# A change to a kernel

A Trainium2 kernel in raw Bass. Each change is traced through the code before it is run; then its result is given, and at the end why.

## The inputs

From the reference program:

~~~python
kernel_name = 'mk_adaln_attn_ffn_d1_seqx_r8_65ba74'
~~~

The reference program's inputs, by name, type and shape:

~~~text
x: float32 [4, 256, 256]
fside_BxSxS_0: float32 [4, 256, 256]
cond_512: float32 [4, 64]
L0_cond_w: float32 [256]
L0_cond_u: float32 [256]
L0_attn_Wq: float32 [256, 2048]
L0_attn_Wk: float32 [256, 512]
L0_attn_Wv: float32 [256, 512]
L0_attn_Wg: float32 [2048, 4]
L0_attn_Wd: float32 [512, 4]
L0_attn_Wo: float32 [2048, 256]
L0_cond2_w: float32 [256]
L0_cond2_u: float32 [256]
L0_ffn_gate_weight: float32 [64, 256]
L0_ffn_gate_up_weights: float32 [64, 256, 192]
L0_ffn_down_weights: float32 [64, 96, 256]
~~~

## The kernel

This version passes the check below. Parts that the changes do not touch are left out, as marked.

~~~python
from contextlib import ExitStack
import numpy as np
import concourse.bass as bass
from concourse import mybir
ALU = mybir.AluOpType
ACT = mybir.ActivationFunctionType
AX = mybir.AxisListType
F32 = mybir.dt.float32
F32R = mybir.dt.float32r
U32 = mybir.dt.uint32
I32 = mybir.dt.int32
SP_ENGINE = mybir.EngineType.SP
PE_ENGINE = mybir.EngineType.PE
ACT_ENGINE = mybir.EngineType.Activation
DVE_ENGINE = mybir.EngineType.DVE
P = 128
KIB = 1024
SLAB = 219 * KIB + 512
BIG = float(2.0 ** 100)
FLT_MIN = float(np.finfo(np.float32).tiny)
FLT_BIG = 3.0e38
EXP_CAP = 30.0
SIG_CAP = 88.0
BANK = 512
def adaln_attn_ffn(nc, x_t, side_t, cond, wu_t, wq_l, wk_l, wv_l, wq_t, wv_t, wgd_l, wo_l, gw_t, experts, out):
    _, NB, CC, T = side_t.shape
    C = CC * P
    NT = NB * T
    NTB = NT // P
    TB = T // P
    HD = P
    H = wq_l.shape[2] // HD
    KV = wk_l.shape[2] // HD
    G = H // KV
    NE = gw_t.shape[2]
    EW = experts.shape[2]
    I2 = (EW - C) // CC
    I = I2 // 2
    TD = cond.shape[1]
    TOPK = 8
    SCALE = float(HD) ** -0.5
    NU = NB * KV
    RW = C + 4
    CAP = NT
    HALF = NT // 2
    R = P // 2
    MORE = P
    NMORE = CAP // R - 1
    NROW = 10
    NCOPY = 4
    LOADS = 16
    PER = NE // LOADS
    NOUT = 6
    NPAIR = NT * TOPK
    assert C == 256 and T == 256 and G == 4 and NTB == 8 and TOPK == 8
    assert NE + (NT * TOPK - NE) // R <= NE + MORE and NE % (2 * LOADS) == 0
    bias_d = nc.dram_tensor("bias_rows", [NB, KV, T], F32, kind="Internal").ap()
    empty_d = nc.dram_tensor("empty_rows", [NB, KV, T], F32, kind="Internal").ap()
    slot_d = nc.dram_tensor("slot_rows", [NE * CAP, RW], F32, kind="Internal").ap()
    pair_d = nc.dram_tensor("pair_rows", [NPAIR, C], F32, kind="Internal").ap()
    with ExitStack() as ctx:
        slab_base = [0]
        slab = ctx.enter_context(nc.sbuf_tensor("slab", [P, SLAB // 4], F32))
        base = nc.sbuf_base - SLAB
        def at(name, shape, off, dt=F32):
            return nc.alloc_sbuf_tensor_at(name, shape, dt, offset=base + off)
        def sem(name):
            return ctx.enter_context(nc.semaphore(name))
        ps = ctx.enter_context(nc.psum_tensor("ps", [P, 8, BANK], F32))
        o = 0
        def take(n):
            nonlocal o
            r = o
            o += n
            return r
# ... lines 76 to 81 left out
        def tiny(name, shape):
            n = int(np.prod(shape[1:])) * 4
            t = at(name, shape, so[0])
            so[0] += (n + 31) // 32 * 32
            assert so[0] <= small + 2 * KIB + 256
            return t
# ... lines 88 to 181 left out
        before = at("before", [P, 3, NE], row_off)
# ... lines 183 to 231 left out
        cond_in = sem("cond_in")
        cond_exp = sem("cond_exp")
        cond_uv = sem("cond_uv")
        cond_scan = sem("cond_scan")
        cond_sum = sem("cond_sum")
        h_full, h_hi, h_lo = sem("h_full"), sem("h_hi"), sem("h_lo")
        proj_done, proj_hi, proj_lo = sem("proj_done"), sem("proj_hi"), sem("proj_lo")
        gate_exp = sem("gate_exp")
        bias_ready = sem("bias_ready")
        empty_ready = sem("empty_ready")
        rows_stored = sem("rows_stored")
        bm_loaded = [sem("bm_loaded0"), sem("bm_loaded1")]
        em_loaded = [sem("em_loaded0"), sem("em_loaded1")]
        bm_ready = sem("bm_ready")
        scores, logits, exps, recips, norms = (sem(n) for n in ("scores", "logits", "exps", "recips", "norms"))
        pt_done, pt_copied = sem("pt_done"), sem("pt_copied")
        ot_done, ot_copied = sem("ot_done"), sem("ot_copied")
        out_done, x_added = sem("out_done"), sem("x_added")
        zeroed = sem("zeroed")
        sig2_ready, h2_full = sem("sig2_ready"), sem("h2_full")
        rt_logits, rt_shift, rt_exp, rt_pick, rt_comb = (
            sem(n) for n in ("rt_logits", "rt_shift", "rt_exp", "rt_pick", "rt_comb"))
        tri_zero, consts_ready, pad_set, ids_set = sem("tri_zero"), sem("consts_ready"), sem("pad_set"), sem("ids_set")
        h2_turned, x2_turned, rows_x, x2_copied = (sem(n) for n in ("h2_turned", "x2_turned", "rows_x", "x2_copied"))
        pos_done, rows_w, counted, cols_ready, cols_turned, rows_ready = (
            sem(n) for n in ("pos_done", "rows_w", "counted", "cols_ready", "cols_turned", "rows_ready"))
        sent = [sem("sent0"), sem("sent1")]
        last_sent = [sem(f"last_sent{j}") for j in range(TOPK)]
        cols_read = sem("cols_read")
        key_made = sem("key_made")
        wts_ld = [sem(f"wts_ld{i}") for i in range(LOADS)]
        rows_ld = [sem(f"rows_ld{i}") for i in range(NROW)]
        gu_copied, dn_copied = sem("gu_copied"), sem("dn_copied")
        xt_done, xt_copied, gu_done, silu_done, act_ready, at_done, at_copied, dn_done, out_copied, dest_ready = (
            sem(n) for n in ("xt_done", "xt_copied", "gu_done", "silu_done", "act_ready", "at_done", "at_copied", "dn_done",
                             "out_copied", "dest_ready"))
        scattered = [sem(f"scattered{i}") for i in range(NOUT)]
        pe_folded, y_copied = sem("pe_folded"), sem("y_copied")
        summed, y_ready, stored = sem("summed"), sem("y_ready"), sem("stored")
        def round_projs(u):
            b, n = divmod(u, KV)
            r = [("Q", u + 2, i) for i in range(2)] if u + 2 < NU else []
            if b + 1 < NB:
                r += ([("G", b + 1, 0), ("V", b + 1, 0)], [("B", b + 1, 0), ("V", b + 1, 1)], [("K", b + 1, 0)], [("K", b + 1, 1)])[n]
            return r
        first_projs = [("G", 0, 0), ("K", 0, 0), ("K", 0, 1), ("B", 0, 0), ("Q", 0, 0), ("Q", 0, 1),
                       ("V", 0, 0), ("V", 0, 1), ("Q", 1, 0), ("Q", 1, 1)]
        order = {}
        for j in first_projs + [j for u in range(NU) for j in round_projs(u)]:
            order[j] = len(order)
        jobs = [(0, 0), (0, 1), (0, 2), (1, 0), (0, 3), (1, 1), (1, 2), (1, 3)]
        job_no = {j: i for i, j in enumerate(jobs)}
        PARTS = 5
        round_jobs = [(c, b, part) for c, b in jobs[2:] for part in range(PARTS)]
        def round_parts(u):
            return round_jobs[2 * u:2 * u + 1], round_jobs[2 * u + 1:2 * u + 2]
        routed_from = (4, 9, 12)
        block_round = (6, 7, 11, 12, 13, 14)
        def routed(u, step):
            return [b for b, r in enumerate(routed_from) if r + step == u]
        QUICK = NB - 2
        quick_block = lambda t: t // TB == QUICK
        def routed_quick(u, step):
            return [b for b in routed(u, step) if b == QUICK]
        def routed_slow(u, step):
            return [b for b in routed(u, step) if b != QUICK]
        def sent_in(u):
            return [t for t, r in enumerate(block_round) if r == u]
        turned_bank = (5, 6, 4)
        turn_bank = lambda t: 4 if t == NTB - 1 else 3
        sent_ahead = lambda t: 16 * TOPK * (t // 2)
        LAST = (NTB - 2, NTB - 1)
        row_buf = lambda t: 2 if t == NTB - 1 else t % 2
        last_bank = (2, 5)
        HELD = NE - TOPK
        FIXED, EXTRA = NE // 2, MORE // 2
        SEQ = list(range(HELD // 2)) + list(range(FIXED, FIXED + EXTRA)) + list(range(HELD // 2, FIXED))
        NDBL = len(SEQ)
        pair_ld = [[wts_ld[2 * r + h] for h in range(2)] for r in range(TOPK)]
        wts_landing = 16 * (PER // 2)
        pair_landing = wts_landing + 16
        GROUPS = [[d] for d in range(TOPK // 2)] + [[d, d + 1] for d in range(TOPK // 2, NDBL, 2)]
        NG = len(GROUPS)
        group_of = {d: g for g, ds in enumerate(GROUPS) for d in ds}
        FIRST_EXTRA = SEQ.index(FIXED)
        LAST_EXTRA = FIRST_EXTRA + EXTRA - 1
        ROUNDS = [[g] for g in range(TOPK // 2)] + [[g, g + 1] for g in range(TOPK // 2, NG, 2)]
        NR = len(ROUNDS)
        TABLE_AT = 5
        IDLE = (5, 2, 3, 2)
        AHEAD = 8
        late_two = free_scored + 7
        def two_kept(i):
            return wts[:, 2 * i * EW:2 * (i + 1) * EW].rearrange("p (e n) -> p e n", e=2)
        def two_experts(i):
            return experts[2 * i:2 * i + 2].rearrange("e p n -> p e n")
        def out_rows(d):
            return eout_first[:, d] if d < 3 else eout[:, d % NOUT]
        block = ctx.enter_context(nc.Block())
        HB = NTB // 2
        @block.sync
        def _(sp):
            by_batch = lambda a, b: a[:, :, b * T:(b + 1) * T]
            sp.dma_start(by_batch(vT, 0), side_t[:, 0]).then_inc(ld_side[0], 16)
            sp.dma_start(wu[:], wu_t).then_inc(ld_wu, 16)
            sp.dma_start(cond_b[:], cond.rearrange("(o b) d -> o (b d)", o=1).to_broadcast([P, NB * TD])).then_inc(ld_cond, 16)
            sp.dma_start(wgd_sb[:], wgd_l).then_inc(ld_wgd, 16)
            for i in range(KV):
                sp.dma_start(wT[:, i * G:(i + 1) * G], wq_t[:, i * G:(i + 1) * G]).then_inc(ld_wtq[i], 16)
            sp.dma_start(wvT[:], wv_t).then_inc(ld_wvt, 16)
            sp.dma_start(xT[:], x_t).then_inc(ld_x, 16)
            sp.dma_start(wq_raw[:], wq_l).then_inc(ld_wq, 16)
            sp.dma_start(wk[:], wk_l).then_inc(ld_wk, 16)
            sp.dma_start(wv[:], wv_l).then_inc(ld_wv, 16)
            sp.dma_start(by_batch(vT, 1), side_t[:, 1]).then_inc(ld_side[1], 16)
            for b in range(2, NB):
                sp.dma_start(by_batch(vT, b), side_t[:, b]).then_inc(ld_side[b], 16)
            sp.dma_start(gwT[:], gw_t).then_inc(ld_gw, 16)
            sp.dma_start(wo_sb[:], wo_l).then_inc(ld_wo, 16)
            for b in range(NB):
                sp.wait_ge(proj_hi, order[("B", b, 0)] + 1)
                sp.dma_start(bias_d[b].rearrange("n (t p) -> (n t) p", p=P), brow[:]).then_inc(rows_stored, 16)
                sp.wait_ge(empty_ready, b + 1)
                sp.dma_start(empty_d[b].rearrange("n (t p) -> (n t) p", p=P), erow[:]).then_inc(rows_stored, 16)
                sp.wait_ge(rows_stored, 32 * (b + 1))
                if b >= 2:
                    sp.wait_ge(logits, 3 * KV * (b - 1))
                    sp.wait_ge(ot_done, 2 * KV * (b - 1))
                else:
                    sp.wait_ge(gate_mix, 1)
                row = lambda d, n: d[b:b + 1, :, 0:n].to_broadcast([P, KV, n])
                sp.dma_start(bm1[b % 2][:], row(bias_d, T)).then_inc(bm_loaded[b % 2], 16)
                sp.dma_start(bm0[b % 2][:], row(bias_d, P)).then_inc(bm_loaded[b % 2], 16)
                if b < 2:
                    sp.wait_ge(wq_lo, KV - 1 + b)
                sp.dma_start(emp[b % 2][:].bitcast(F32), row(empty_d, P)).then_inc(em_loaded[b % 2], 16)
                if b == 0:
                    sp.wait_ge(zeroed, 1)
                    first_rows = slot_d.rearrange("(e r) c -> r e c", e=NE)[0:R]
                    sp.dma_start(first_rows, zero[0:R].unsqueeze(1).to_broadcast([R, NE, RW])).then_inc(zeroed, 16)
            def load_two(i):
                sp.dma_start(two_kept(i), two_experts(i)).then_inc(wts_ld[2 * i // PER], 16)
            def load_rows(d, first):
                if d >= NROW:
                    sp.wait_ge(dest_ready, group_of[d - NROW] + 1)
                for h in range(2):
                    sp.dma_start(xrow[d % NROW][h * R:(h + 1) * R], slot_d[first[h], :]).then_inc(rows_ld[d % NROW], 16)
            sp.wait_ge(proj_done, len(order))
            for i in range(free_projected):
                load_two(i)
            sp.wait_ge(scores, 3 * NU)
            for i in range(free_projected, free_scored):
                load_two(i)
            sp.wait_ge(h2_full, NB)
            sp.wait_ge(out_done, NB + TB)
            for i in range(free_scored, late_two):
                load_two(i)
            for i in range(2):
                sp.wait_ge(sent[i], sent_ahead(LAST[i]))
            base_of = {}
            for d in range(NDBL):
                if d < TOPK // 2:
                    sp.wait_ge(last_sent[2 * d], 16 * len(LAST))
                    sp.wait_ge(last_sent[2 * d + 1], 16 * len(LAST))
                if d == 3:
                    sp.wait_ge(x2_turned, NTB // 2)
                j = SEQ[d]
                if j < FIXED:
                    load_rows(d, [slice((2 * j + h) * CAP, (2 * j + h) * CAP + R) for h in range(2)])
                else:
                    m = j - FIXED
                    if m == 0:
                        sp.wait_ge(rows_ready, 1)
                    if m % AHEAD == 0:
                        _, r16 = nc.values_load_multi_w_load_instructions(
                            t_rows[0:1, 2 * m:2 * (m + AHEAD)], engines=[SP_ENGINE], min_val=0, max_val=NE * CAP - R,
                            skip_runtime_bounds_check_because="each is 0 or an expert's base plus at most its row count less one tile")
                        for k in range(AHEAD):
                            base_of[m + k] = r16[2 * k:2 * k + 2]
                    load_rows(d, [bass.ds(r, R) for r in base_of[m]])
            sp.wait_ge(dn_done, group_of[LAST_EXTRA] + 1)
            for r in range(TOPK):
                last = NDBL - TOPK // 2 + r // 2
                if r % 2 == 0:
                    for i in range(NOUT) if r == 0 else [last % NOUT]:
                        sp.wait_ge(scattered[i], 16 * len(range(i, last + 1, NOUT)))
                k = TOPK - 1 - r
                for h in range(2):
# ... lines 420 to 430 left out
        def _(pool):
# ... lines 432 to 437 left out
            def f32(a):
                return a.bitcast(F32)
            def cond_products(job):
                n = job_no[job]
                b = job[1]
                pool.wait_ge(cond_exp, n + 1)
                nc.gpsimd.tensor_tensor(eukv[:], euk[:], vT[:, :, b * T:(b + 1) * T], ALU.mult).then_inc(cond_uv, 1)
            def cond_sums(job):
                n = job_no[job]
                pool.wait_ge(cond_scan, n + 1)
                pool.wait_ge(cond_uv, n + 1)
                nc.gpsimd.tensor_tensor(df[:], df[:], euk[:], ALU.add).then_inc(cond_sum, 1)
                nc.gpsimd.tensor_tensor(nf[:], nf[:], eukv[:], ALU.add).then_inc(cond_sum, 1)
            def masks(b):
                pool.wait_ge(bm_loaded[b % 2], 32 * (b // 2 + 1))
                for m in (bm0[b % 2][:], bm1[b % 2][:, :, P:T]):
                    nc.gpsimd.affine_select(out=m, in_=m, compare_op=ALU.is_ge, fill=BIG, base=0,
                                            pattern=[[0, KV], [-1, P]], channel_multiplier=1).then_inc(bm_ready, 1)
            def number_rows(t):
                r = rows[t % 2]
                if sent_ahead(t):
                    pool.wait_ge(sent[t % 2], sent_ahead(t))
                nc.gpsimd.iota(r[:, :, C + 1], pattern=[[NT, TOPK]], base=t, channel_multiplier=NTB,
                               allow_small_or_imprecise_dtypes=True).then_inc(ids_set, 1)
                pool.wait_ge(ids_set, t + 1)
                pool.wait_ge(rows_x, t + 1)
# ... lines 464 to 473 left out
            def send_rows(t, picks):
                r = rows[t % 2]
                for k in picks:
                    pool.wait_ge(rows_w, t * TOPK + k + 1)
                    nc.gpsimd.indirect_dma_start(
                        out=slot_d, out_offset=bass.IndirectOffsetOnAxis(ap=pair_slot[:, t, k:k + 1], axis=0),
                        in_=r[:, k, :], in_offset=None).then_inc(sent[t % 2], 16)
            def wq_low(n):
                pool.wait_ge(wq_hi, n + 1)
                w = slice(n * G * HD, (n + 1) * G * HD)
                nc.gpsimd.tensor_tensor(wql[:, :, w], wq_raw[:, :, w], f32(wqh[:, :, w]), ALU.subtract).then_inc(wq_lo, 1)
# ... lines 485 to 497 left out
            for u in range(NU):
                b, n = divmod(u, KV)
                for slot in round_parts(u):
                    for c, jb, part in slot:
                        if part == 0:
                            cond_products((c, jb))
                        if part == 2:
# ... lines 505 to 508 left out
                            cond_sums((c, jb))
                if n == 1 and b + 1 < NB:
                    masks(b + 1)
                if u == KV:
# ... lines 513 to 556 left out
        def _(act):
            seq = [0]
            def link(ins):
                seq[0] += 1
                ins.then_inc(act_seq, 1)
                act.wait_ge(act_seq, seq[0])
# ... lines 563 to 592 left out
            def cond_exps(job):
                act.wait_ge(cond_in, job_no[job] + 1)
                nc.scalar.activation(ek[:], ek[:], ACT.Exp)
                nc.scalar.activation(euk[:], euk[:], ACT.Exp).then_inc(cond_exp, 1)
            def h_hi_part(b):
                act.wait_ge(h_full, b + 1)
                copy(hh[:, b % 2], hf[:, b % 2]).then_inc(h_hi, 1)
            def normalise(u):
                act.wait_ge(recips, u + 1)
                for lg, c in ((lg0, 0), (lg1, G)):
                    for h in range(G):
                        t = lg[u % 2][:, h, :]
                        ins = copy(t, t, rinv[:, u % 2, c + h:c + h + 1])
                    ins.then_inc(norms, 1)
# ... lines 607 to 616 left out
            def load_table(func, i):
                nc.scalar.activation(scrap[:, i:i + 1], tf[:, 0:1], func)
            def route_sig(b):
                act.wait_ge(x_added, b + 1)
                act.wait_ge(cond_uv, job_no[(1, b)] + 1)
                act.wait_ge(cond_scan, job_no[(1, b)] + 1)
                s_ = slice(b * T, (b + 1) * T)
                nc.scalar.activation(vT[:, :, s_], xT[:, :, s_], ACT.Sigmoid).then_inc(sig2_ready, 1)
            def sig_block(i):
                act.wait_ge(x_added, NB + i)
                act.wait_ge(cond_uv, job_no[(1, NB - 1)] + 1)
                act.wait_ge(cond_scan, job_no[(1, NB - 1)] + 1)
                s_ = slice(LAST[i] * P, (LAST[i] + 1) * P)
                nc.scalar.activation(vT[:, :, s_], xT[:, :, s_], ACT.Sigmoid).then_inc(sig2_ready, 1)
            def route_exp(b):
                act.wait_ge(rt_shift, b + (TB if b == NB - 1 else 1))
                nc.scalar.activation(rl[:], rl[:], ACT.Exp).then_inc(rt_exp, 1)
            def fill_rows(t):
                act.wait_ge(pad_set, 2)
                act.wait_ge(h2_turned, t + 1)
                if t == LAST[1]:
                    act.wait_ge(pt_done, 3 * NU)
                elif sent_ahead(t):
                    act.wait_ge(sent[t % 2], sent_ahead(t))
                copy(rows[row_buf(t)][:, :, 0:C], ps[:, turn_bank(t), 0:C].unsqueeze(1).to_broadcast([P, TOPK, C])).then_inc(rows_x, 1)
# ... lines 642 to 652 left out
            def wq_high(n):
                act.wait_ge(ld_wq, 16)
                w = slice(n * G * HD, (n + 1) * G * HD)
                copy(wqh[:, :, w], wq_raw[:, :, w]).then_inc(wq_hi, 1)
# ... lines 657 to 676 left out
            for u in range(NU):
# ... lines 678 to 690 left out
                for c, jb, part in early:
                    if part == 0:
                        cond_exps((c, jb))
                    if part == 4 and c == 0:
                        h_hi_part(jb)
                for b in routed(u, 0):
# ... lines 697 to 720 left out
                for c, jb, part in late:
                    if part == 0:
                        cond_exps((c, jb))
                    if part == 4 and c == 0:
                        h_hi_part(jb)
            load_table(ACT.Sigmoid, 0)
# ... lines 727 to 733 left out
            def copy_turned(a):
                n = len(GROUPS[a])
                act.wait_ge(at_done, a + 1)
                if a >= 2:
                    act.wait_ge(dn_done, a - 1)
                copy(aT[a % 2][0:I, 0:n, :], ps[0:I, 4 + a % 2, 0:n * P].rearrange("p (k t) -> p k t", k=n)).then_inc(at_copied, 1)
            def silu(u):
                n = len(GROUPS[u])
                act.wait_ge(gu_done, u + 1)
                if u >= 1:
                    act.wait_ge(act_ready, u)
                nc.scalar.activation(sact[:, 0:n, :], ps[:, 2 + u % 2, 0:n * I2].rearrange("p (k i) -> p k i", k=n)[:, :, 0:I],
                                     ACT.Silu).then_inc(silu_done, 1)
            def copy_out(a):
                d, n = GROUPS[a][0], len(GROUPS[a])
                act.wait_ge(dn_done, a + 1)
                act.wait_ge(dest_ready, a + 1)
                for x in GROUPS[a]:
                    if x >= NOUT:
# ... lines 753 to 758 left out
            def load_two(i):
                if i == free_kept:
                    act.wait_ge(rows_ready, 1)
                nc.scalar.dma_start(two_kept(i), two_experts(i)).then_inc(wts_ld[2 * i // PER], 16)
# ... lines 763 to 786 left out
            next_two = late_two
            for g in range(NR + 2):
                us = ROUNDS[g - 1] if 1 <= g <= NR else []
                outs = ROUNDS[g - 2] if g >= 2 else []
                if g == 3:
                    act.wait_ge(rows_ld[3], 32)
# ... lines 793 to 795 left out
                for a in outs:
                    copy_turned(a)
                for u in us:
                    silu(u)
                for a in outs:
                    copy_out(a)
                for u in us:
                    copy_down(u)
                if g > 2:
                    for i in range(next_two, min(next_two + len(outs), FIXED)):
                        load_two(i)
                        next_two += 1
# ... lines 808 to 811 left out
        def _(dve):
            seq = [0]
            def link(ins):
                seq[0] += 1
                ins.then_inc(dve_seq, 1)
                dve.wait_ge(dve_seq, seq[0])
            V = nc.vector
# ... lines 819 to 854 left out
            def rev(a):
                return a[:, ::-1]
            def scan_back(c, b, cc):
                dd = decay[:, c, cc, b:b + 1].to_broadcast([P, T])
                V.tensor_tensor_scan(out=rev(nb_[:, cc, 0:T]), data0=dd, data1=rev(ekv[:, cc, :]), initial=0.0, op0=ALU.mult, op1=ALU.add)
                return V.tensor_tensor_scan(out=rev(db_[:, cc, 0:T]), data0=dd, data1=rev(ek[:, cc, :]), initial=0.0, op0=ALU.mult, op1=ALU.add)
            def join_scans(c, b, scanned):
                link(scanned)
                for cc in range(CC):
                    dd = decay[:, c, cc, b:b + 1]
                    V.scalar_tensor_tensor(out=nf[:, cc, :], in0=nb_[:, cc, 1:T + 1], scalar=dd, in1=nf[:, cc, :], op0=ALU.mult, op1=ALU.add)
                    ins = V.scalar_tensor_tensor(out=df[:, cc, :], in0=db_[:, cc, 1:T + 1], scalar=dd, in1=df[:, cc, :], op0=ALU.mult, op1=ALU.add)
                ins.then_inc(cond_scan, 1)
            def h_lo_part(b):
                dve.wait_ge(h_hi, b + 1)
                V.tensor_tensor(hl[:, b % 2], hf[:, b % 2], f32(hh[:, b % 2]), ALU.subtract).then_inc(h_lo, 1)
# ... lines 871 to 919 left out
            def row_sums(u):
                dve.wait_ge(exps, 3 * u + 3)
                link(V.scalar_tensor_tensor(out=rsum[:, u % 2, 0:G], in0=mneg[:, u % 2, 0:G], scalar=float(T - P) / BIG,
                                            in1=rsum[:, u % 2, 0:G], op0=ALU.mult, op1=ALU.add))
                V.reciprocal(rinv[:, u % 2, :], rsum[:, u % 2, :]).then_inc(recips, 1)
            wide = lambda a: a.unsqueeze(2).to_broadcast([P, TB, NE])
            route_ps = ps[:, 2, 0:TB * NE].rearrange("p (t e) -> p t e", t=TB)
            def route_h(b):
                dve.wait_ge(sig2_ready, b + 1)
                s_ = slice(b * T, (b + 1) * T)
                V.tensor_tensor(vT[:, :, s_], vT[:, :, s_], sig[:, :, s_], ALU.mult).then_inc(h2_full, 1)
            def route_shift(b):
                dve.wait_ge(rt_logits, b + 1)
                link(V.tensor_reduce(rmx[:], route_ps, AX.X, ALU.max))
                V.tensor_tensor(rl[:], route_ps, wide(rmx[:]), ALU.subtract).then_inc(rt_shift, 1)
# ... lines 935 to 952 left out
            def route_key(b):
                dve.wait_ge(pos_done, b + 1)
                V.scalar_tensor_tensor(out=key[:], in0=route_ps, scalar=1.0, in1=e_base[:].unsqueeze(1).to_broadcast([P, TB, NE]),
                                       op0=ALU.add, op1=ALU.add).then_inc(key_made, 1)
                dve.wait_ge(key_made, b + 1)
                link(V.tensor_tensor(key[:], key[:], picked[:], ALU.mult))
            def route_slots(b):
                for t in range(TB):
                    ins = V.max(ktop[:, TB * b + t, :], key[:, t, :])
                link(ins)
                hs = slice(TB * b, TB * (b + 1))
                link(V.tensor_scalar(pair_slot[:, hs], ktop[:, hs], -1.0, None, ALU.add))
# ... lines 965 to 1019 left out
            for u in range(NU):
# ... lines 1021 to 1060 left out
                if u == NU - 1:
                    dve.wait_ge(out_done, NB)
                    xs = xT[:, :, b * T:(b + 1) * T]
                    link(V.tensor_tensor(xs, ps[:, 7, :].rearrange("p (m t) -> p m t", m=CC), xs, ALU.add))
                elif n == KV - 1:
                    dve.wait_ge(out_done, b + 1)
                    xs = xT[:, :, b * T:(b + 1) * T]
                    V.tensor_tensor(xs, ps[:, 7, :].rearrange("p (m t) -> p m t", m=CC), xs, ALU.add).then_inc(x_added, 1)
                if u == 0:
                    h_lo_part(1)
                for c, jb, part in early + late:
                    if part == 4 and c == 0:
                        h_lo_part(jb)
                if u + 2 < NU:
# ... lines 1075 to 1085 left out
            def add_block(i):
                dve.wait_ge(out_done, NB + i + 1)
                xs = xT[:, :, last_cols(i)]
                V.tensor_tensor(xs, ps[:, i, 0:CC * P].rearrange("p (m t) -> p m t", m=CC), xs, ALU.add).then_inc(x_added, 1)
            def h2_block(i):
                dve.wait_ge(sig2_ready, NB + i)
                s_ = last_cols(i)
                V.tensor_tensor(vT[:, :, s_], vT[:, :, s_], sig[:, :, s_], ALU.mult).then_inc(h2_full, 1)
            def shift_block(i):
                dve.wait_ge(rt_logits, NB + i)
                link(V.tensor_reduce(rmx[:, i:i + 1], last_ps(i), AX.X, ALU.max))
                V.tensor_scalar(rl[:, i, :], last_ps(i), rmx[:, i:i + 1], None, ALU.subtract).then_inc(rt_shift, 1)
            def slots_block(i):
                dve.wait_ge(pos_done, NB + i)
                V.scalar_tensor_tensor(out=key[:, i, :], in0=last_ps(i), scalar=1.0, in1=e_base[:], op0=ALU.add,
                                       op1=ALU.add).then_inc(key_made, 1)
                dve.wait_ge(key_made, NB + i)
                link(V.tensor_tensor(key[:, i, :], key[:, i, :], picked[:, i, :], ALU.mult))
                link(V.max(ktop[:, LAST[i], :], key[:, i, :]))
                link(V.tensor_scalar(pair_slot[:, LAST[i], :], ktop[:, LAST[i], :], -1.0, None, ALU.add))
            def last_hit(m):
                j, i = divmod(m, len(LAST))
                k, n = TOPK - 1 - j, LAST[i]
                if m >= TOPK:
                    dve.wait_ge(rows_w, TOPK * LAST[0] + m - TOPK + 1)
                V.scalar_tensor_tensor(out=hit[:, m % TOPK, :], in0=key[:, i, :], scalar=ktop[:, n, k:k + 1], in1=rcomb[:, i, :],
                                       op0=ALU.is_equal, op1=ALU.mult, accum_out=rows[row_buf(n)][:, k, C:C + 1]).then_inc(rows_w, 1)
# ... lines 1113 to 1121 left out
            slots_block(0)
            last_hit(0)
            slots_block(1)
            dve.wait_ge(pt_done, 3 * NU)
            dve.wait_ge(pad_set, 3)
            for m in range(1, TOPK * len(LAST)):
                last_hit(m)
            link(V.tensor_scalar(upper[:], iota_p[:], float(R), float(R), ALU.is_ge, ALU.mult))
            link(V.tensor_tensor(row_in[:], iota_p[:], upper[:], ALU.subtract))
            link(V.tensor_scalar(row_back[:], row_in[:], -1.0, float(R - 1), ALU.mult, ALU.add))
            dve.wait_ge(counted, 1)
            cnt = ps[:, 0, 0:NE]
            flat = lambda a: a.rearrange("p e i -> p (e i)")
            part = lambda h: slice(h * R, (h + 1) * R)
            for h in range(2):
                ins = V.tensor_scalar(valid[part(h), 0:FIXED], ps[part(h), 0, h:NE:2], row_in[part(h), 0:1], None, ALU.is_gt)
            link(ins)
            link(V.tensor_scalar(to_dump[:, 0:FIXED], valid[:, 0:FIXED], 1.0, dump_p[:, 0:1], ALU.is_lt, ALU.mult))
            V.tensor_tensor(t_left[:], cnt.unsqueeze(2).to_broadcast([P, NE, NMORE]),
                            i_off[:].unsqueeze(1).to_broadcast([P, NE, NMORE]), ALU.subtract).then_inc(cols_read, 1)
            dve.wait_ge(cols_read, 1)
            def tile_table(step):
                if step == 0:
                    V.tensor_scalar(t_num[:], t_left[:], float(R), None, ALU.min)
                    link(V.tensor_scalar(t_has[:], t_left[:], 0.0, None, ALU.is_gt))
                elif step == 1:
                    V.tensor_tensor_scan(out=flat(t_left[:]), data0=ones[:, 0:1].to_broadcast([P, NE * NMORE]), data1=flat(t_has[:]),
                                         initial=0.0, op0=ALU.mult, op1=ALU.add)
                    link(V.tensor_tensor(ei_row[:], t_num[:], ei_row[:], ALU.add))
                    link(V.tensor_tensor(t_left[:], t_left[:], t_has[:], ALU.mult))
                elif step < 5:
                    of = (ei_row, t_num, ei_off)[step - 2]
                    link(V.scalar_tensor_tensor(out=flat(t_has[:]), in0=flat(t_left[:]), scalar=tile_no[:, 0:1], in1=flat(of[:]),
                                                op0=ALU.is_equal, op1=ALU.mult, accum_out=t_cols[:, step - 2:step - 1]))
                    if step == 4:
                        V.tensor_copy(t_has[:, 0, 0:1], t_cols[:, 0:1]).then_inc(cols_ready, 1)
                else:
                    dve.wait_ge(cols_turned, 1)
                    V.tensor_copy(t_off[:], ps[:, 5, 2 * P:3 * P].rearrange("p (m h) -> p h m", h=2))
                    V.tensor_copy(t_rows[:], ps[:, 5, 0:P]).then_inc(rows_ready, 1)
                    for h in range(2):
                        ins = V.tensor_scalar(valid[part(h), FIXED:FIXED + EXTRA], ps[part(h), 5, P + h:2 * P:2], row_back[part(h), 0:1],
                                              None, ALU.is_gt)
                    link(ins)
                    V.tensor_scalar(to_dump[:, FIXED:FIXED + EXTRA], valid[:, FIXED:FIXED + EXTRA], 1.0, dump_p[:, 0:1], ALU.is_lt,
                                    ALU.mult).then_inc(cols_read, 1)
            def copy_turned_rows(g):
                n = len(GROUPS[g])
                dve.wait_ge(xt_done, g + 1)
                if g >= len(xg):
                    dve.wait_ge(gu_done, g - len(xg) + 1)
                V.tensor_copy(xg[g % len(xg)][:, 0:n].rearrange("p k a t -> p (k a t)"), ps[:, g % 2, 0:n * C]).then_inc(xt_copied, 1)
            def find_rows(g):
                if GROUPS[g][0] == FIRST_EXTRA:
                    dve.wait_ge(cols_read, 2)
                for d in GROUPS[g]:
                    j = SEQ[d]
                    V.tensor_copy(wcol[:, d:d + 1], xrow[d % NROW][:, C:C + 1])
                    ins = V.scalar_tensor_tensor(out=dest[:, d:d + 1], in0=xrow[d % NROW][:, C + 1:C + 2], scalar=valid[:, j:j + 1],
                                                 in1=to_dump[:, j:j + 1], op0=ALU.mult, op1=ALU.add)
                ins.then_inc(dest_ready, 1)
            def weigh(u):
                dve.wait_ge(silu_done, u + 1)
                if u >= 2:
                    dve.wait_ge(at_done, u - 1)
                for k, d in enumerate(GROUPS[u]):
                    ins = V.scalar_tensor_tensor(out=aact[u % 2][:, k, :], in0=sact[:, k, :], scalar=wcol[:, d:d + 1],
                                                 in1=ps[:, 2 + u % 2, k * I2 + I:(k + 1) * I2], op0=ALU.mult, op1=ALU.mult)
                ins.then_inc(act_ready, 1)
            gu_off = {}
            def copy_gate_up(g):
                for d in GROUPS[g]:
                    m = SEQ[d] - FIXED
                    if m < 0:
                        continue
                    if m == 0:
                        dve.wait_ge(rows_ready, 1)
                        for i in range(LOADS):
                            dve.wait_ge(wts_ld[i], wts_landing)
                    if m % AHEAD == 0:
                        _, o8 = nc.values_load_multi_w_load_instructions(
                            t_off[0:1, 1, m:m + AHEAD], engines=[DVE_ENGINE], min_val=0, max_val=(NE - 1) * EW,
                            skip_runtime_bounds_check_because="each is 0 or an expert's number times the width of its weights")
                        for k in range(AHEAD):
                            gu_off[m + k] = o8[k]
                    if m >= NCOPY:
                        dve.wait_ge(gu_done, group_of[FIRST_EXTRA + m - NCOPY] + 1)
                    V.tensor_copy(copy_gu[m % NCOPY][:], wts[:, bass.ds(gu_off[m], CC * I2)]).then_inc(gu_copied, 1)
            for g in range(NR + 1):
                ins_ = ROUNDS[g] if g < NR else []
                for x in ins_:
                    copy_turned_rows(x)
                    find_rows(x)
                us = ROUNDS[g - 1] if g else []
                for k in range(max(len(us), len(ins_))):
                    if k < len(us):
                        dve.wait_ge(dest_ready, us[k] + 1)
                        weigh(us[k])
                    if k < len(ins_):
                        copy_gate_up(ins_[k])
                if g == TABLE_AT:
                    tile_table(5)
                if g == 0:
                    tile_table(0)
                    tile_table(1)
                elif g == 1:
                    tile_table(2)
                    tile_table(3)
                elif g == 2:
                    tile_table(4)
            for r in range(TOPK):
                dve.wait_ge(pair_ld[r][0], pair_landing)
                ins = V.tensor_tensor(x2tm[:, 0:HB], x2tm[:, 0:HB], pairs[r][:, 0:HB], ALU.add)
                if r + 1 < TOPK:
                    link(ins)
            ins.then_inc(y_ready, 1)
        @block.tensor
        def _(pe):
            def mm3(o_, a, b_, start, stop):
                nc.tensor.matmul(o_, a[0], b_[0], start=start, stop=False)
                nc.tensor.matmul(o_, a[0], b_[1], start=False, stop=False)
                return nc.tensor.matmul(o_, a[1], b_[0], start=False, stop=stop)
            T_ = lambda o_, i_, n=P: nc.tensor.transpose(o_, i_, ident[0:n, 0:n])
            pe.wait_ge(ld_wgd, 16)
            for m in range(H):
                if m % G == 0:
                    pe.wait_ge(ld_wtq[m // G], 16)
                nc.tensor.matmul(ps[0:KV, 7, 0:C], wgd_sb[:, m, :], wT[:, m, :], start=(m == 0), stop=(m == H - 1))
            pe.wait_ge(ld_wvt, 16)
            for m in range(KV):
                ins = nc.tensor.matmul(ps[0:KV, 7, C:2 * C], wgd_sb[:, H + m, :], wvT[:, m, :], start=(m == 0), stop=(m == KV - 1))
            ins.then_inc(gate_mix, 1)
            pe.wait_ge(ident_ready, 2)
            pe.wait_ge(gmix_out, 1)
            for j in range(2 * CC):
                ins = T_(ps[:, 6, j * KV:(j + 1) * KV], gmix[:, j // CC, j % CC * P:(j % CC + 1) * P], KV)
            ins.then_inc(gmix_turned, 1)
            def proj(j):
                kind, i, h = j
                k = order[j]
                b = i // KV if kind == "Q" else i
                p = ps[:, k % 2, :]
                if k == 0:
                    pe.wait_ge(gate_mix_out, 1)
                if k >= 2:
                    pe.wait_ge(proj_lo, k - 1)
                if kind == "G":
                    pe.wait_ge(h_full, b + 1)
                    for t in range(TB):
                        for cc in range(CC):
                            ins = nc.tensor.matmul(p[:, t * 2 * KV:(t + 1) * 2 * KV], hf[:, b % 2, cc, t * P:(t + 1) * P], wgd[:, cc, :],
                                                   start=(cc == 0), stop=(cc == CC - 1))
                elif kind == "B":
                    pe.wait_ge(bias_ready, b + 1)
                    ins = T_(p[0:8, 0:P], bneg[:].rearrange("p n t -> p (n t)"))
                elif kind == "V":
                    if i == 0:
                        pe.wait_ge(ld_wv, 16)
                    pe.wait_ge(h_full, b + 1)
                    for cc in range(CC):
                        ins = nc.tensor.matmul(p, hf[:, b % 2, cc, h * P:(h + 1) * P], wv[:, cc, :], start=(cc == 0), stop=(cc == CC - 1))
                elif kind == "K":
                    if i == 0:
                        pe.wait_ge(ld_wk, 16)
                    pe.wait_ge(h_full, b + 1)
                    for m in range(2):
                        for cc in range(CC):
                            ins = nc.tensor.matmul(p[:, m * T:(m + 1) * T], wk[:, cc, (2 * h + m) * HD:(2 * h + m + 1) * HD],
                                                   hf[:, b % 2, cc, :], start=(cc == 0), stop=(cc == CC - 1))
                else:
                    pe.wait_ge(h_lo, b + 1)
                    if i < KV:
                        pe.wait_ge(wq_lo, i + 1)
                    for m in range(2):
                        head = (i % KV) * G + 2 * h + m
                        for cc in range(CC):
                            s_ = slice(head * HD, (head + 1) * HD)
                            ins = mm3(p[:, m * T:(m + 1) * T], (wqh[:, cc, s_], wql[:, cc, s_]), (hh[:, b % 2, cc, :], hl[:, b % 2, cc, :]),
                                      cc == 0, cc == CC - 1)
                ins.then_inc(proj_done, 1)
            def make_scores(u):
                b, n = divmod(u, KV)
                pe.wait_ge(proj_lo, order[("K", b, 0) if n == 0 and b else ("Q", u, 1)] + 1)
                for i in range(3):
                    if u:
                        pe.wait_ge(logits, 3 * (u - 1) + i + 1)
# ... lines 1308 to 1312 left out
                    if i == 1:
                        for t in sent_in(u - 2):
                            pe.wait_ge(rows_x, t + 1)
                    if i == 2 and u >= 2:
                        pe.wait_ge(pt_copied, 3 * (u - 2) + 3)
                    heads = range(G) if i == 0 else range(2 * (i - 1), 2 * i)
# ... lines 1319 to 1351 left out
            def project_out(u):
                b, n = divmod(u, KV)
                pe.wait_ge(ot_copied, 2 * u + 2)
                if u == 0:
                    pe.wait_ge(ld_wo, 16)
                if n == 0 and b:
                    pe.wait_ge(x_added, b)
                for m in range(CC):
                    for h in range(G):
                        ins = nc.tensor.matmul(ps[:, 7, m * T:(m + 1) * T], wo_sb[:, n * G + h, m * P:(m + 1) * P], oT[:, h, :],
                                               start=(n == 0 and m == 0 and h == 0),
                                               stop=((n == KV - 1 or u == NU - 2) and m == CC - 1 and h == G - 1))
                if n == KV - 1 or u == NU - 2:
                    ins.then_inc(out_done, 1)
            def project_last(i):
                pe.wait_ge(ot_copied, 2 * (NU - 1) + i + 1)
                pe.wait_ge(proj_lo, len(order))
                for m in range(CC):
                    for h in range(G):
                        ins = nc.tensor.matmul(ps[:, i, m * P:(m + 1) * P], wo_sb[:, (KV - 1) * G + h, m * P:(m + 1) * P],
                                               oT[:, h, i * P:(i + 1) * P], start=(m == 0 and h == 0), stop=(m == CC - 1 and h == G - 1))
                ins.then_inc(out_done, 1)
            def logits_block(i):
                pe.wait_ge(h2_full, NB + i)
                pe.wait_ge(key_made, NB - 1)
                pe.wait_ge(logits, 3 * NU)
                for cc in range(CC):
                    ins = nc.tensor.matmul(ps[:, last_bank[i], 0:NE], vT[:, cc, LAST[i] * P:(LAST[i] + 1) * P], gwT[:, cc, :],
                                           start=(cc == 0), stop=(cc == CC - 1))
                ins.then_inc(rt_logits, 1)
            def positions_block(i):
                pe.wait_ge(rt_shift, NB + i)
                pe.wait_ge(rt_pick, LAST[i] + 1)
                o_ = ps[:, last_bank[i], 0:NE]
                nc.tensor.matmul(o_, tri[:], picked[:, i, :], start=True, stop=False)
                nc.tensor.matmul(o_, ones[:], before[:, LAST[i] % 3, :], start=False, stop=True).then_inc(pos_done, 1)
# ... lines 1388 to 1408 left out
            def turn_block(t, u):
                pe.wait_ge(logits, 3 * min(u + 1, NU - 1) + turn_bank(t) - 1)
                if t:
                    pe.wait_ge(rows_x, t if turn_bank(t) == 3 else t - 1)
                for cc in range(CC):
                    ins = T_(ps[:, turn_bank(t), cc * P:(cc + 1) * P], vT[:, cc, t * P:(t + 1) * P])
                ins.then_inc(h2_turned, 1)
# ... lines 1416 to 1421 left out
            for u in range(NU):
# ... lines 1423 to 1439 left out
                for j in projs[nq:]:
                    proj(j)
                if n == 2 and u != NU - 2:
                    project_out(u)
                if u + 2 < NU:
                    make_scores(u + 2)
                if n != 2 and u != NU - 1:
                    project_out(u)
                for c in routed_quick(u + 1, 2):
                    route_positions(c, u + 1)
            def turn_tokens(src, k, done):
                for t in range(2):
                    for cc in range(CC):
                        ins = T_(ps[:, 6 + k % 2, (t * CC + cc) * P:(t * CC + cc + 1) * P],
                                 src[:, cc, (2 * k + t) * P:(2 * k + t + 1) * P])
                ins.then_inc(done, 1)
# ... lines 1456 to 1459 left out
                turn_block(t, NU - 1)
            for i in range(TB):
                positions_block(i)
            nc.tensor.matmul(ps[:, 0, 0:NE], ones[:], before[:, NTB % 3, :], start=True, stop=True).then_inc(counted, 1)
            for k in range(4):
                if k >= 2:
                    pe.wait_ge(x2_copied, k - 1)
                turn_tokens(xT, k, x2_turned)
            pe.wait_ge(cols_read, 1)
            pe.wait_ge(x2_copied, NTB // 2)
            off_of = {}
            def turn_rows(g):
                if g >= 2:
                    pe.wait_ge(xt_copied, g - 1)
                for k, d in enumerate(GROUPS[g]):
                    pe.wait_ge(rows_ld[d % NROW], 32 * (d // NROW + 1))
                    for cc in range(CC):
                        ins = T_(ps[:, g % 2, (k * CC + cc) * P:(k * CC + cc + 1) * P], xrow[d % NROW][:, cc * P:(cc + 1) * P])
                ins.then_inc(xt_done, 1)
            def turn_act(a):
                pe.wait_ge(act_ready, a + 1)
                if a >= 2:
                    pe.wait_ge(at_copied, a - 1)
                if a == TABLE_AT:
                    pe.wait_ge(cols_read, 2)
                for k in range(len(GROUPS[a])):
                    ins = T_(ps[0:I, 4 + a % 2, k * P:(k + 1) * P], aact[a % 2][:, k, :])
                ins.then_inc(at_done, 1)
            def gate_up(u):
                for d in GROUPS[u]:
                    m = SEQ[d] - FIXED
                    if m == 0:
                        pe.wait_ge(rows_ready, 1)
                        for i in range(LOADS):
                            pe.wait_ge(wts_ld[i], wts_landing)
                    if 0 <= m and m % AHEAD == 0:
                        _, o8 = nc.values_load_multi_w_load_instructions(
                            t_off[0:1, 0, m:m + AHEAD], engines=[PE_ENGINE], min_val=0, max_val=(NE - 1) * EW,
                            skip_runtime_bounds_check_because="each is 0 or an expert's number times the width of its weights")
                        for k in range(AHEAD):
                            off_of[m + k] = o8[k]
                pe.wait_ge(xt_copied, u + 1)
                if u >= 2:
                    pe.wait_ge(act_ready, u - 1)
                for k, d in enumerate(GROUPS[u]):
                    j = SEQ[d]
                    if j < FIXED:
                        pe.wait_ge(wts_ld[2 * j // PER], wts_landing)
                    else:
                        m = j - FIXED
                        pe.wait_ge(gu_copied, m + 1)
                    for cc in range(CC):
                        for h in range(2):
                            if j < FIXED:
                                w = (2 * j + h) * EW + cc * I2
                                moving = wts[:, w:w + I2]
                            elif h == 0:
                                moving = wts[:, bass.ds(off_of[m] + cc * I2, I2)]
                            else:
                                moving = copy_gu[m % NCOPY][:, cc * I2:(cc + 1) * I2]
                            ins = nc.tensor.matmul(ps[h * R:(h + 1) * R, 2 + u % 2, k * I2:(k + 1) * I2],
                                                   xg[u % len(xg)][:, k, cc, h * R:(h + 1) * R], moving, start=(cc == 0), stop=(cc == CC - 1))
                ins.then_inc(gu_done, 1)
            def down(a):
                pe.wait_ge(at_copied, a + 1)
                if a >= 2:
                    pe.wait_ge(out_copied, a - 1)
                for k, d in enumerate(GROUPS[a]):
                    j = SEQ[d]
                    if j >= FIXED:
                        m = j - FIXED
                        pe.wait_ge(dn_copied, m + 1)
                    for h in range(2):
                        if j < FIXED:
                            w = (2 * j + h) * EW + CC * I2
                            moving = wts[0:I, w:w + C]
                        elif h == 0:
                            moving = wts[0:I, bass.ds(off_of[m] + CC * I2, C)]
                        else:
                            moving = copy_dn[m % NCOPY][0:I, :]
                        ins = nc.tensor.matmul(ps[h * R:(h + 1) * R, 6 + a % 2, k * C:(k + 1) * C], aT[a % 2][0:I, k, h * R:(h + 1) * R], moving,
                                               start=True, stop=True)
                ins.then_inc(dn_done, 1)
            def keep_clock(n):
                for _ in range(n):
                    nc.tensor.matmul(ps[:, 5, :], ident[:], x2tm[:, 0:2, :].rearrange("p t c -> p (t c)"), start=True, stop=True)
            for g in range(NR + 2):
                outs = ROUNDS[g - 2] if g >= 2 else []
                if g < len(IDLE):
                    keep_clock(IDLE[g])
                for x in ROUNDS[g] if g < NR else []:
                    turn_rows(x)
                for a in outs:
                    turn_act(a)
                for u in ROUNDS[g - 1] if 1 <= g <= NR else []:
                    gate_up(u)
                for a in outs:
                    down(a)
                if g == TABLE_AT:
                    pe.wait_ge(cols_ready, 1)
                    pe.wait_ge(at_copied, g - 1)
                    for k in range(3):
                        ins = T_(ps[:, 5, k * P:(k + 1) * P], t_cols[:, k:k + 1].to_broadcast([P, P]))
                    ins.then_inc(cols_turned, 1)
            for r in range(-1, TOPK):
                if r >= 0:
                    pe.wait_ge(pair_ld[r][1], pair_landing)
                for i in range(2):
                    terms = x2tm if r < 0 else pairs[r]
                    ins = nc.tensor.matmul(ps[:, i, :], ident[:], terms[:, HB + 2 * i:HB + 2 * i + 2].rearrange("p b c -> p (b c)"),
                                           start=(r < 0), stop=(r == TOPK - 1))
                    if r == TOPK - 1:
                        ins.then_inc(pe_folded, 1)
_INS = ['x_t', 'side_t', 'cond_512', 'wu_t', 'wq_l', 'wk_l', 'wv_l', 'wq_t', 'wv_t', 'wgd_l', 'wo_l', 'gw_t', 'experts']
_OUTS = [((4, 256, 256), 'float32')]
def laid_out(np_, inputs):
    by_row = lambda a: np_.ascontiguousarray(np_.reshape(a, (a.shape[0] // P, P, a.shape[1])).transpose(1, 0, 2))
    turned = lambda a: np_.ascontiguousarray(np_.transpose(a, (0, 2, 1)).reshape(a.shape[0], -1, P, a.shape[1]).transpose(2, 0, 1, 3))
    vecs = [inputs["L0_cond_w"], inputs["L0_cond_u"], inputs["L0_cond2_w"], inputs["L0_cond2_u"]]
    return {
        "x_t": by_row(np_.reshape(inputs["x"], (-1, inputs["x"].shape[2])).T),
        "side_t": turned(inputs["fside_BxSxS_0"]),
        "wu_t": np_.ascontiguousarray(np_.stack([np_.reshape(v, (-1, P)) for v in vecs]).reshape(-1, P).T),
        "wq_l": by_row(inputs["L0_attn_Wq"]),
        "wk_l": by_row(inputs["L0_attn_Wk"]),
        "wv_l": by_row(inputs["L0_attn_Wv"]),
        "wq_t": by_row(inputs["L0_attn_Wq"].T),
        "wv_t": by_row(inputs["L0_attn_Wv"].T),
        "wgd_l": by_row(np_.concatenate([inputs["L0_attn_Wg"], inputs["L0_attn_Wd"]])),
        "wo_l": by_row(inputs["L0_attn_Wo"]),
        "gw_t": by_row(inputs["L0_ffn_gate_weight"].T),
    }
def kernel(**inputs):
    import numpy as _np
    import concourse.bacc as _bacc
    from concourse import mybir as _mybir
    from concourse.bass_utils import run_bass_kernel_spmd as _run
    nc = _bacc.Bacc("TRN2", target_bir_lowering=False, num_devices=1, dynamic_dma_scratch_size=4096)
    arrays, args = {}, []
    inputs = dict(inputs, **laid_out(_np, inputs))
    gu, dn = inputs["L0_ffn_gate_up_weights"], inputs["L0_ffn_down_weights"]
    ne, inner, width = dn.shape
    packed = _np.zeros((ne, 128, 2 * gu.shape[2] + width), dn.dtype)
    packed[:, :, :2 * gu.shape[2]] = _np.reshape(gu, (ne, 2, 128, gu.shape[2])).transpose(0, 2, 1, 3).reshape(ne, 128, -1)
    packed[:, :inner, 2 * gu.shape[2]:] = dn
    inputs = dict(inputs, experts=packed)
    for name in _INS:
        a = _np.ascontiguousarray(inputs[name])
        arrays[f"in_{name}_dram"] = a
        args.append(nc.dram_tensor(f"in_{name}_dram", a.shape, _mybir.dt.from_np(a.dtype), kind="ExternalInput").ap())
    for i, (shape, dtype) in enumerate(_OUTS):
        dt = _mybir.dt.from_np(_np.dtype(dtype))
        args.append(nc.dram_tensor(f"out_{i}_dram", shape, dt, kind="ExternalOutput").ap())
    adaln_attn_ffn(nc, *args)
    r = _run(nc, [arrays], core_ids=[0])
    return r.results[0]["out_0_dram"]
~~~

## The check

Each version is built for the chip and then run in the instruction-level simulator with its race detector on. The run must end, and the outputs must be finite and agree with the reference within bounds. A version can fail by a data race, a semaphore race, a deadlock, NaN or inf, wrong values, a read of memory that it has not written, or a refusal by the build. The simulator fills memory that was never written with NaN and refuses most reads of bytes that still belong to an earlier tile.

## Change 1, to the kernel above

~~~diff
--- before.py
+++ after.py
@@ -319,6 +319,7 @@
         NR = len(ROUNDS)
         TABLE_AT = 5
         IDLE = (5, 2, 3, 2)
+        OLD_FIRST = range(1, TOPK // 2 + 1)
         AHEAD = 8
         late_two = free_scored + 7
         def two_kept(i):
@@ -1209,12 +1210,16 @@
                     V.tensor_copy(copy_gu[m % NCOPY][:], wts[:, bass.ds(gu_off[m], CC * I2)]).then_inc(gu_copied, 1)
             for g in range(NR + 1):
                 ins_ = ROUNDS[g] if g < NR else []
+                us = ROUNDS[g - 1] if g else []
+                if g in OLD_FIRST:
+                    for u in us:
+                        dve.wait_ge(dest_ready, u + 1)
+                        weigh(u)
                 for x in ins_:
                     copy_turned_rows(x)
                     find_rows(x)
-                us = ROUNDS[g - 1] if g else []
                 for k in range(max(len(us), len(ins_))):
-                    if k < len(us):
+                    if k < len(us) and g not in OLD_FIRST:
                         dve.wait_ge(dest_ready, us[k] + 1)
                         weigh(us[k])
                     if k < len(ins_):
@@ -1547,7 +1552,8 @@
                 outs = ROUNDS[g - 2] if g >= 2 else []
                 if g < len(IDLE):
                     keep_clock(IDLE[g])
-                for x in ROUNDS[g] if g < NR else []:
+                xs = ROUNDS[g] if g < NR else []
+                for x in xs if g not in OLD_FIRST else []:
                     turn_rows(x)
                 for a in outs:
                     turn_act(a)
@@ -1555,6 +1561,8 @@
                     gate_up(u)
                 for a in outs:
                     down(a)
+                for x in xs if g in OLD_FIRST else []:
+                    turn_rows(x)
                 if g == TABLE_AT:
                     pe.wait_ge(cols_ready, 1)
                     pe.wait_ge(at_copied, g - 1)
~~~

### Trace

1. Hunks in order.
 - `OLD_FIRST = range(1, TOPK // 2 + 1)` gives rounds 1, 2, 3, 4.
 - Vector loop: in those rounds `weigh(u)` for `ROUNDS[g-1]` moves ahead of `copy_turned_rows`/`find_rows`, with its `dest_ready` wait. It touches `aact`, `sact`, `wcol`, banks 2/3, `act_ready`. `us` is computed earlier.
 - Inner `k` loop: weighing is skipped in those rounds, so none is doubled.
 - Tensor loop: in those rounds `turn_rows` (banks 0/1, `xt_done`) moves behind `turn_act`, `gate_up`, `down`.

2. Contents of the rounds. TOPK//2 = 4, so GROUPS begins [0],[1],[2],[3],[4,5],[6,7] and ROUNDS begins [0],[1],[2],[3],[4,5],[6,7]. Each of rounds 1 to 4 therefore weighs exactly one group, 0 to 3. Round 4 still turns two groups, 4 and 5. Round 5 is back to the old order. Every group is still weighed once and turned once, in ascending order, so all counters keep their numbering.

3. Does round 1 hang? TensorE after round 0 has raised `xt_done` to 1; VectorE's copy raises `xt_copied` to 1. Round 1 on TensorE: `gate_up(0)` waits `xt_copied >= 1`, `gu_done` becomes 1, then `turn_rows(1)` has no `xt_copied` wait (g < 2). ScalarE's `silu(0)` waits `gu_done >= 1`. VectorE waits `dest_ready >= 1` (raised in round 0) and `silu_done >= 1`, weighs, then waits `xt_done >= 2`. All of these producers sit earlier on their queues, so round 1 runs through.

4. Rounds 2 and 3.
 - Round 2 TensorE: `turn_act(0)` needs `act_ready` 1 (round 1); `gate_up(1)` needs `xt_copied` 2 (round 1 copy); `down(0)` needs `at_copied` 1; `turn_rows(2)` needs `xt_copied` 1. ScalarE: `copy_turned(0)`, then `silu(1)` needs `gu_done` 2 and `act_ready` 1, then `copy_out(0)` needs `dn_done` 1. VectorE: `weigh(1)` needs `silu_done` 2, then `xt_done` 3.
 - Round 3: `gate_up(2)` needs `act_ready` 1 and `xt_copied` 3; `weigh(2)` needs `at_done` 1 from round 2. ScalarE's `rows_ld[3] >= 32` depends on the sync queue's `last_sent` and `x2_turned`, both raised independently of these rounds.
 No wait points forward.

5. Round 4 and the switch back. `gate_up(3)` needs `xt_copied` 4 and `act_ready` 2; `down(2)` needs `out_copied` 1 (its increment is in the partly left-out `copy_out`, with unchanged order). `turn_rows(4)` needs 3 and `turn_rows(5)` needs 4 copies, all from round 3 or earlier. `copy_turned_rows(5)` waits `gu_done >= 6 - len(xg)`; `len(xg)` is unseen, but with 2 it is 4, reached by `gate_up(3)`, now earlier on TensorE. Round 5: `turn_rows(6)`, `(7)` need 5 and 6, both copied in round 4; `gate_up(5)` needs `xt_copied` 6 and `act_ready` 4, both from round 4. No cycle.

6. Could `weigh` read `wcol` too early? The Trainium skill's VectorE page warns that a same-engine read after write is not safe by queue order. `find_rows(u)` writes `wcol` one round earlier and its last instruction raises `dest_ready`; the moved lines keep `dve.wait_ge(dest_ready, u + 1)`. The only writer is covered.

7. PSUM collisions. Banks 0/1: `turn_rows(g)` still waits `xt_copied >= g-1`, and `turn_rows(1)` only moves later. Banks 2/3: `gate_up(2)` and `(3)` wait `act_ready` 1 and 2, so `weigh` and the preceding `silu` have finished. Bank 3's last earlier reader is `fill_rows(6)` on ScalarE; `gate_up(1)` follows `turn_act(0)`, hence `act_ready` 1 and `silu(0)`, later on that queue. Bank 5: `keep_clock` stays at the round's head, its last use in round 3 preceding `turn_act(1)` there, the first other bank-5 write. Banks 6/7 were released by `x2_copied`.

8. Table building. `tile_table(2)` to `(5)` stay at the end of rounds 1, 2 and 5; the turn into bank 5 still waits `at_copied >= 4`. Undisturbed.

9. A lost indirect order: formerly `turn_rows(1)` waited `rows_ld[1]` before `gate_up(0)`, so `silu(0)` and `weigh(0)` followed the sends `last_sent[2]`, `[3]`. Now only `rows_ld[0]` precedes. If `sact`, `aact` or `eout_first` shared bytes with a row buffer still being sent, this would race. The layout lines 88 to 181 are left out, so no overlap can be shown. `eout_first` is separate from `eout` for d < 3, and `eout[3]` is written only in round 5, after `rows_ld[3]`.

10. Weighing: counts, values and printed waits agree. The riskiest access is the earlier `weigh(0)` writing `aact[0]` with `sact` and `wcol`; `dest_ready`, `silu_done` and `at_done` close its visible hazards. The remaining doubt is the unseen layout, against which nothing printed speaks. The forecast is a pass.

Verdict before the run: it passes the check (chance of passing: 77 in 100).

### Result

The version passed the check. It also gave the right result on a Trainium2 chip.

## Why change 1 passed

A near version failed with a data race:

~~~text
RaceCondition: Single-core race (core 0)
READ(wcol_161) without proper synchronization with prior op WRITE(wcol_161) which is DVE instruction #728, but this READ is only synchronized with DVE instructions through #727.
Prior Instruction I-5294 : DVE TensorCopy out=[dt.float32@wcol_161_set+3:[[96, 128], [1, 1]]] in=[dt.float32@xrow3_175_set+256:[[260, 128], [1, 1]]] 
[cut]
~~~

From that version to this one:

~~~diff
--- before.py
+++ after.py
@@ -1214,4 +1214,5 @@
                 if g in OLD_FIRST:
                     for u in us:
+                        dve.wait_ge(dest_ready, u + 1)
                         weigh(u)
                 for x in ins_:
~~~

The most exposed place is `weigh(u)`, which in rounds 1 to 4 now runs before the same round's `copy_turned_rows`. It reads `wcol[:, d:d + 1]`, written by `find_rows` on the same engine. `dve.wait_ge(dest_ready, u + 1)` keeps it right: `ins.then_inc(dest_ready, 1)` sits on the `dest` instruction issued after the `wcol` copy. The rule: the Trainium skill's VectorE page warns that a same-engine read after write is not safe by queue order, and for this pair the race detector wants a wait or an explicit drain between the two.

The near version lacks only that wait. Its message names the write from `xrow3` to column 3 of `wcol`, so the reader is likely `weigh(3)` in round 4. Sync reaches only #727, likely `copy_turned_rows(3)`, through `xt_copied`, `gu_done` and `silu_done`; #728 is the `wcol` copy after it. Columns 0 to 2 are likely spared by the `link` waits of `tile_table(0)` to `tile_table(4)` in rounds 0 to 2; round 3 has none. The kernel before the change had the same `dest_ready` wait before each `weigh`.

The order of waits also stays acyclic: of `xt_copied`, `gate_up(u)` needs only the count reached in the previous round, so `turn_rows` may follow it.

The trace in hindsight. Step 6 decided it, naming the very line whose removal raced. Steps 3 to 5 recount correctly and no wait points forward. Step 10 is false in "The riskiest access is the earlier `weigh(0)`": column 0 is also covered by the `link` waits of `tile_table(0)` and `tile_table(1)` in round 0, while the message shows column 3, so `weigh(3)` in round 4 is the exposed one. Its naming of `at_done` is false too: `weigh(0)` does not wait for it, since `weigh` waits for `at_done` only under `if u >= 2`. Step 9 rested on the left-out layout, and step 5 partly on the unseen `len(xg)`; the pass shows no race and no hang from either. The chip run gave the right result.

To carry over. When a consumer is moved earlier on VectorE, check that a semaphore wait still covers the last write of each operand, and look first at the round that has no other wait in between.
